# Splitting the low-part evacuation of the transposed attention output, and its handshake with the next pair's score matmuls

A Trainium2 kernel in raw Bass, reviewed for correctness before it was run.

## The reference

~~~python
import numpy as np
import jax
import jax.numpy as jnp
def _softmax(x, axis=-1):
    return jax.nn.softmax(x, axis=axis)
def _gelu(x):
    return jax.nn.gelu(x, approximate=True)
def _silu(x):
    return jax.nn.silu(x)
def _sigmoid(x):
    return jax.nn.sigmoid(x)
def _layernorm(x, axis=-1, eps=1e-05):
    m = jnp.mean(x, axis=axis, keepdims=True)
    v = jnp.var(x, axis=axis, keepdims=True)
    return (x - m) / jnp.sqrt(v + eps)
def _scatter_add(tgt, idx, src, axis=0):
    return tgt.at[idx].add(src)
def _segment_sum(src, seg, n):
    return jax.ops.segment_sum(src, seg, n)
kernel_name = 'mk_seq_postln_d1_jaxref_r8_594410'
def setup_inputs(seed: int=0):
    np.random.seed(seed)
    _w = jnp.asarray
    def _L0_attn_setup():
        import jax, jax.numpy as jnp
        import numpy as np
        B, T, D = (1, 256, 128)
        H, DH, DV, DF = (16, 64, 64, 512)
        EPS_LN = 1e-05
        EPS_DEN = 1e-06
        def _layernorm(x, g, b):
            m = jnp.mean(x, axis=-1, keepdims=True)
            v = jnp.mean((x - m) ** 2, axis=-1, keepdims=True)
            return (x - m) / jnp.sqrt(v + EPS_LN) * g + b
        def _phi(x):
            return jax.nn.elu(x) + 1.0
        def _linear_attention(x, Wq, Wk, Wv, Wo):
            b, t, d = x.shape
            Q = _phi((x @ Wq).reshape(b, t, H, DH)).transpose(0, 2, 1, 3)
            K = _phi((x @ Wk).reshape(b, t, H, DH)).transpose(0, 2, 1, 3)
            V = (x @ Wv).reshape(b, t, H, DV).transpose(0, 2, 1, 3)
            KV = jnp.einsum('bhti,bhtj->bhtij', K, V)
            S = jnp.cumsum(KV, axis=2)
            z = jnp.cumsum(K, axis=2)
            num = jnp.einsum('bhti,bhtij->bhtj', Q, S)
            den = jnp.maximum(jnp.einsum('bhti,bhti->bht', Q, z), EPS_DEN)[..., None]
            out = (num / den).transpose(0, 2, 1, 3).reshape(b, t, H * DV)
            return out @ Wo
        key = jax.random.key(seed)
        ks = jax.random.split(key, 8)
        s = 0.02
        return {'x': jax.random.normal(ks[0], (B, T, D), dtype=jnp.float32), 'ln1_g': jnp.ones((D,), jnp.float32), 'ln1_b': jnp.zeros((D,), jnp.float32), 'Wq': jax.random.normal(ks[1], (D, H * DH), jnp.float32) * s, 'Wk': jax.random.normal(ks[2], (D, H * DH), jnp.float32) * s, 'Wv': jax.random.normal(ks[3], (D, H * DV), jnp.float32) * s, 'Wo': jax.random.normal(ks[4], (H * DV, D), jnp.float32) * s, 'ln2_g': jnp.ones((D,), jnp.float32), 'ln2_b': jnp.zeros((D,), jnp.float32), 'Wf1': jax.random.normal(ks[5], (D, DF), jnp.float32) * s, 'Wf2': jax.random.normal(ks[6], (DF, D), jnp.float32) * s}
    _L0_attn_in = _L0_attn_setup()
    def _L0_ffn_setup():
        import jax, jax.numpy as jnp
        import numpy as np
        B, S, H, F, E, K = (4, 256, 128, 512, 8, 2)
        key = jax.random.key(seed)
        ks = jax.random.split(key, 4)
        sc = lambda d: 1.0 / np.sqrt(d)
        return {'x': jax.random.normal(ks[0], (B, S, H), jnp.float32), 'gate_w': jax.random.normal(ks[1], (H, E), jnp.float32) * sc(H), 'gate_b': jnp.zeros((E,), jnp.float32), 'w1': jax.random.normal(ks[2], (E, H, F), jnp.float32) * sc(H), 'b1': jnp.zeros((E, F), jnp.float32), 'w2': jax.random.normal(ks[3], (E, F, H), jnp.float32) * sc(F), 'b2': jnp.zeros((E, H), jnp.float32)}
    _L0_ffn_in = _L0_ffn_setup()
    _d = {'L0_attn_x': _L0_attn_in['x'], 'L0_attn_ln1_g': _L0_attn_in['ln1_g'], 'L0_attn_ln1_b': _L0_attn_in['ln1_b'], 'L0_attn_Wq': _L0_attn_in['Wq'], 'L0_attn_Wk': _L0_attn_in['Wk'], 'L0_attn_Wv': _L0_attn_in['Wv'], 'L0_attn_Wo': _L0_attn_in['Wo'], 'L0_attn_ln2_g': _L0_attn_in['ln2_g'], 'L0_attn_ln2_b': _L0_attn_in['ln2_b'], 'L0_attn_Wf1': _L0_attn_in['Wf1'], 'L0_attn_Wf2': _L0_attn_in['Wf2'], 'L0_ffn_gate_w': _L0_ffn_in['gate_w'], 'L0_ffn_gate_b': _L0_ffn_in['gate_b'], 'L0_ffn_w1': _L0_ffn_in['w1'], 'L0_ffn_b1': _L0_ffn_in['b1'], 'L0_ffn_w2': _L0_ffn_in['w2'], 'L0_ffn_b2': _L0_ffn_in['b2']}
    _x0 = _d['L0_attn_x']
    _d['L0_attn_x'] = jax.random.normal(jax.random.fold_in(jax.random.key(seed), 1), (8, 512, 128), dtype=_x0.dtype)
    del _x0
    return _d
def reference(L0_attn_x, L0_attn_ln1_g, L0_attn_ln1_b, L0_attn_Wq, L0_attn_Wk, L0_attn_Wv, L0_attn_Wo, L0_attn_ln2_g, L0_attn_ln2_b, L0_attn_Wf1, L0_attn_Wf2, L0_ffn_gate_w, L0_ffn_gate_b, L0_ffn_w1, L0_ffn_b1, L0_ffn_w2, L0_ffn_b2):
    def _L0_attn_ref(x, ln1_g, ln1_b, Wq, Wk, Wv, Wo, ln2_g, ln2_b, Wf1, Wf2):
        import jax, jax.numpy as jnp
        import numpy as np
        B, T, D = (1, 256, 128)
        H, DH, DV, DF = (16, 64, 64, 512)
        EPS_LN = 1e-05
        EPS_DEN = 1e-06
        def _layernorm(x, g, b):
            m = jnp.mean(x, axis=-1, keepdims=True)
            v = jnp.mean((x - m) ** 2, axis=-1, keepdims=True)
            return (x - m) / jnp.sqrt(v + EPS_LN) * g + b
        def _phi(x):
            return jax.nn.elu(x) + 1.0
        def _linear_attention(x, Wq, Wk, Wv, Wo):
            b, t, d = x.shape
            Q = _phi((x @ Wq).reshape(b, t, H, DH)).transpose(0, 2, 1, 3)
            K = _phi((x @ Wk).reshape(b, t, H, DH)).transpose(0, 2, 1, 3)
            V = (x @ Wv).reshape(b, t, H, DV).transpose(0, 2, 1, 3)
            KV = jnp.einsum('bhti,bhtj->bhtij', K, V)
            S = jnp.cumsum(KV, axis=2)
            z = jnp.cumsum(K, axis=2)
            num = jnp.einsum('bhti,bhtij->bhtj', Q, S)
            den = jnp.maximum(jnp.einsum('bhti,bhti->bht', Q, z), EPS_DEN)[..., None]
            out = (num / den).transpose(0, 2, 1, 3).reshape(b, t, H * DV)
            return out @ Wo
        x = x + _linear_attention(_layernorm(x, ln1_g, ln1_b), Wq, Wk, Wv, Wo)
        h = _layernorm(x, ln2_g, ln2_b)
        x = x + jax.nn.gelu(h @ Wf1, approximate=False) @ Wf2
        return x
    def _L0_ffn_ref(x, gate_w, gate_b, w1, b1, w2, b2):
        import jax, jax.numpy as jnp
        import numpy as np
        B, S, H, F, E, K = (4, 256, 128, 512, 8, 2)
        Bb, Ss, Hh = x.shape
        xf = x.reshape(-1, Hh)
        gate = jax.nn.softmax(xf @ gate_w + gate_b)
        topv, topi = jax.lax.top_k(gate, K)
        topv = topv / topv.sum(-1, keepdims=True)
        combine = (jax.nn.one_hot(topi, gate.shape[-1], dtype=xf.dtype) * topv[..., None]).sum(1)
        def body(acc, p):
            w1e, b1e, w2e, b2e, ce = p
            h = jax.nn.relu(xf @ w1e + b1e)
            y = h @ w2e + b2e
            return (acc + y * ce[:, None], None)
        acc0 = jnp.zeros_like(xf)
        out, _ = jax.lax.scan(body, acc0, (w1, b1, w2, b2, combine.T))
        return out.reshape(Bb, Ss, Hh)
    x = L0_attn_x
    x = _layernorm(x + _L0_attn_ref(x, L0_attn_ln1_g, L0_attn_ln1_b, L0_attn_Wq, L0_attn_Wk, L0_attn_Wv, L0_attn_Wo, L0_attn_ln2_g, L0_attn_ln2_b, L0_attn_Wf1, L0_attn_Wf2), axis=-1)
    x = _layernorm(x + _L0_ffn_ref(x, L0_ffn_gate_w, L0_ffn_gate_b, L0_ffn_w1, L0_ffn_b1, L0_ffn_w2, L0_ffn_b2), axis=-1)
    return x
_drawn_inputs = setup_inputs
def setup_inputs(seed=0):
    import zlib
    import numpy as np
    out = dict(_drawn_inputs(seed))
    spreads = {'L0_attn_ln1_g': (1.0, 0.6),
     'L0_attn_ln1_b': (0.0, 0.317),
     'L0_attn_ln2_g': (1.0, 0.587),
     'L0_attn_ln2_b': (0.0, 0.351),
     'L0_ffn_gate_b': (0.0, 0.1),
     'L0_ffn_b1': (0.0, 0.1),
     'L0_ffn_b2': (0.0, 0.1)}
    factors = {'L0_attn_Wq': 66.408, 'L0_attn_Wk': 22.733}
    for name, (base, spread) in spreads.items():
        noise = np.random.default_rng([zlib.crc32(name.encode()), seed]).standard_normal(out[name].shape)
        drawn = base * np.exp(spread * noise) if base else spread * noise
        out[name] = jnp.asarray(drawn.astype(out[name].dtype))
    for name, factor in factors.items():
        out[name] = (out[name] * factor).astype(out[name].dtype)
    return out
~~~

## The kernel before

This version passed the check below.

Parts that the change does not touch are left out, as marked.

~~~python
from contextlib import ExitStack
import concourse.bass as bass
from concourse import mybir
F32 = mybir.dt.float32
F32R = mybir.dt.float32r
BF16 = mybir.dt.bfloat16
U32 = mybir.dt.uint32
I32 = mybir.dt.int32
ALU = mybir.AluOpType
ACT = mybir.ActivationFunctionType
AX = mybir.AxisListType
P = 128
B, T, D = 8, 512, 128
CH = T // P
H, DH = 16, 64
PAIRS = H // 2
DV1 = DH + 1
NF = 4
F = NF * P
E = 8
TOKENS = B * T
EPS_LN = 1e-5
EPS_DEN = 1e-6
WIDE = 2 * P
REGION = TOKENS + WIDE
PAIR_ROWS = 2 * TOKENS
ROW = 132
TILES = 39
RING = 8
YRING = 4
EARLY = 16
DUMMY = TILES - PAIR_ROWS // WIDE
PAD_DEST = PAIR_ROWS
DUMMY_DEST = PAD_DEST + E * WIDE
WORK = 19
RESULTS = DUMMY_DEST + E * WIDE
TWO_ROWS = 2 * T * (B - 2)
SETTLED = TWO_ROWS // WIDE + E - 1
BESIDE = 3
UNITS = [(b, 0, CH) for b in range(B - 2)] + [(b, c, CH // 2) for b in (B - 2, B - 1) for c in (0, CH // 2)]
def build(nc, x_d, ln1_g, ln1_b, wq_d, wk_d, wv_d, wo_d, ln2_g, ln2_b, wf1_d, wf2_d,
          gate_w, gate_b, w1_d, b1_d, w2_d, b2_d, out_d):
    rows_d = nc.dram_tensor("routed_rows", (E * REGION + DUMMY * WIDE, ROW), F32, kind="Internal").ap()
    res_d = nc.dram_tensor("expert_results", (RESULTS, D), F32, kind="Internal").ap()
    x3_d = nc.dram_tensor("moe_input", (TOKENS, D), F32, kind="Internal").ap()
    with ExitStack() as ctx:
        def sb(name, shape, dt=F32):
            return ctx.enter_context(nc.sbuf_tensor(name, shape, dt))
        def sem(name):
            return ctx.enter_context(nc.semaphore(name))
# ... lines 51 to 75 left out
        gT = [sb(f"gT_{k}", [P, NF, T], F32R) for k in ("hi", "lo")]
        oT = [sb(f"oT_{k}", [P, T], F32R) for k in ("hi", "lo")]
        state = sb("state", [P, CH - 1, DV1])
        routed = sb("routed", [P, CH, 2, ROW])
# ... lines 80 to 115 left out
        MS = TOKENS // WIDE
        gt32 = take(E * MS).rearrange("p (e m) -> p e m", e=E)
        REST = TILES - EARLY
        le = take(EARLY * E, ring_end).rearrange("p (t e) -> p t e", e=E)
        assert SETTLED + RING == TILES and spot[0] <= 11 * T
        le2 = take(REST * 2 * E, 12 * T).rearrange("p (t e) -> p t e", e=2 * E)
        assert spot[0] <= 13 * T
# ... lines 123 to 152 left out
        dest = sb("dest", [P, CH, 2])
        cnt = sb("cnt", [P, E])
        start = sb("start", [P, 2 * E + 1])
        cnt6 = sb("cnt6", [P, E])
        step2 = sb("step2", [P, 2 * E])
        nt2 = sb("nt2", [P, 2 * E])
        ntc2 = sb("ntc2", [P, 2 * E])
        low_c = sb("low_c", [P, E])
        high_c = sb("high_c", [P, E])
        nt = sb("nt", [P, E])
        ntc = sb("ntc", [P, E])
        one_e = sb("one_e", [P, 2 * E])
        probe = sb("probe", [P, 2])
        m32 = sb("m32", [P, MS])
        tidx = sb("tidx", [P, TILES])
        en = sb("en", [P, TILES])
        cx = sb("cx", [P, TILES])
        second = sb("second", [P, TILES])
        tile_e = sb("tile_e", [P, TILES], I32)
        tile_r = sb("tile_r", [P, TILES], I32)
        padi = sb("padi", [P, E], U32)
        pcol = sb("pcol", [P, 1])
        padf = sb("padf", [P, 2 * E, 2])
        u_stats = sb("u_stats", [P, len(UNITS), CH, 6])
        u_mv = sb("u_mv", [P, len(UNITS), CH, 2])
        u_ve = sb("u_ve", [P, len(UNITS), CH])
        u_rs = sb("u_rs", [P, len(UNITS), CH])
        u_nmr = sb("u_nmr", [P, len(UNITS), CH])
        def ps(name, n):
            return ctx.enter_context(nc.psum_tensor(name, [P, n * 512], F32))
        bkA, bkB, bkC = (ps(n, 1)[:, :] for n in ("bank_q", "bank_k", "bank_u"))
        sc_banks = ps("banks_sc", 2)[:, :]
        o_banks = ps("banks_o", 2)[:, :]
        bkY = ps("bank_y", 1)[:, :]
        bkE, bkF = sc_banks[:, 0:512], sc_banks[:, 512:1024]
        bkG, bkH = o_banks[:, 0:512], o_banks[:, 512:1024]
        bank = [bkA, bkB, bkC, bkE, bkF, bkG, bkH, bkY]
        ld_stage = [sem(f"ld_stage{n}") for n in range(2)]
        ld_wq, ld_wk, ld_wvo, ld_small, ld_w2_b1, ld_b2 = (
            sem(n) for n in ("ld_wq", "ld_wk", "ld_wvo", "ld_small", "ld_w2_b1", "ld_b2"))
        ld_xln, ld_xres = sem("ld_xln"), sem("ld_xres")
        cst, cst_dve, whi, wlo, w1hi, w1lo = (sem(n) for n in ("cst", "cst_dve", "whi", "wlo", "w1hi", "w1lo"))
        q_mm, k_mm, v_mm, sc_mm, kt_mm, u_mm, o_mm, ot_mm, wo_mm = (
            sem(n) for n in ("q_mm", "k_mm", "v_mm", "sc_mm", "kt_mm", "u_mm", "o_mm", "ot_mm", "wo_mm"))
        q_relu, q_exp, k_relu, k_exp, v_sb, kt_sb, ot_hi, yT_sb = (
            sem(n) for n in ("q_relu", "q_exp", "k_relu", "k_exp", "v_sb", "kt_sb", "ot_hi", "yT_sb"))
        q_phi, k_phi, a_msk, s_part, s_sb, o_den, o_sb, ot_lo = (
            sem(n) for n in ("q_phi", "k_phi", "a_msk", "s_part", "s_sb", "o_den", "o_sb", "ot_lo"))
        ln_st, ln_mv, ln_ve, ln_r, ln_x = ([sem(f"{a}{n}") for n in range(3)]
                                           for a in ("ln_st", "ln_mv", "ln_ve", "ln_r", "ln_x"))
        f1_mm, yt_mm, h2_mm, ff1_mm, ff2_mm, y2_mm, x3_mm, gate_mm, rank_mm = (
            sem(n) for n in ("f1_mm", "yt_mm", "h2_mm", "ff1_mm", "ff2_mm", "y2_mm", "x3_mm", "gate_mm", "rank_mm"))
        h32_sb, h_hi, h_lo, x1_sb, xx_sb, h232_sb, h2_hi, h2_lo, gelu_sb, g_hi, g_lo = (
            sem(n) for n in ("h32_sb", "h_hi", "h_lo", "x1_sb", "xx_sb", "h232_sb", "h2_hi", "h2_lo", "gelu_sb",
                             "g_hi", "g_lo"))
        y2_sb, s3_sb, x3T_sb, lg_sb, lg_st, ex_sb, tp, rk, cnt_sb, rt_sb, dup_sb, x3_st, sct = (
            sem(n) for n in ("y2_sb", "s3_sb", "x3T_sb", "lg_sb", "lg_st", "ex_sb", "tp", "rk", "cnt_sb", "rt_sb", "dup_sb",
                             "x3_st", "sct"))
        plan, nh_set, pads_dmy, dmy_st, pad_st = (sem(n) for n in ("plan", "nh_set", "pads_dmy", "dmy_st", "pad_st"))
        ld_xg = [sem(f"ld_xg{n}") for n in range(RING)]
        res_st = [sem(f"res_st{n}") for n in range(RING)]
        xt_mm, l1_mm, l2_mm, xt_hi, xt_lo, w1_now_hi, w1_now_lo, ht_a, ht_v, yb_sb, yw_sb = (
            sem(n) for n in ("xt_mm", "l1_mm", "l2_mm", "xt_hi", "xt_lo", "w1_now_hi", "w1_now_lo", "ht_a", "ht_v", "yb_sb", "yw_sb"))
        ld_x3 = sem("ld_x3")
        ld_z = [sem(f"ld_z{u}") for u in range(len(UNITS))]
        z_sum, c_sb, c_mm, c_st, c_mv, c_ve, c_r, c_nm, c_out = (
            sem(n) for n in ("z_sum", "c_sb", "c_mm", "c_st", "c_mv", "c_ve", "c_r", "c_nm", "c_out"))
        out_st = sem("out_st")
        def x_of(b):
            return x_d[bass.ds(b, 1), :, :].rearrange("o (c p) d -> p (o c) d", p=P)
        CST_ALL = 14
        PLAN_EARLY = 17
        PLAN_CLASSES = PLAN_EARLY + 5
        PLAN_DONE = PLAN_CLASSES + 18
        HALF = NF // 2
        TP_STEPS = 4
        RK_STEPS = 5
        def applied(u):
            return sum(n for _, _, n in UNITS[:u])
        def apart(eng):
            eng.wait_ge(nh_set, 1)
        block = ctx.enter_context(nc.Block())
        @block.sync
        def _(sp):
            sp.dma_start(xln, x_of(0)).then_inc(ld_xln, 16)
            sp.dma_start(v_aug[:, 0:1024], wq_d).then_inc(ld_wq, 16)
            sp.dma_start(v_aug[:, 1024:2048], wk_d).then_inc(ld_wk, 16)
            sp.dma_start(stage[:, 0, :], wf1_d).then_inc(ld_stage[0], 16)
            sp.dma_start(stage[:, 1, :].rearrange("p (t n) -> p t n", t=NF),
                         wf2_d.rearrange("(t p) n -> p t n", p=P)).then_inc(ld_stage[1], 16)
            def load_xln(b):
                sp.wait_ge(f1_mm, b)
                sp.dma_start(xln, x_of(b)).then_inc(ld_xln, 16)
            def sequence(b):
                if b > 0:
                    sp.wait_ge(xx_sb, b)
                    sp.dma_start(xres, x_of(b)).then_inc(ld_xres, 16)
                if b + 2 < B:
                    load_xln(b + 2)
                if b + 2 < E:
                    sp.wait_ge(w1lo, b + 1)
                    sp.dma_start(stage[:, b % 2, :], w1_d[b + 2]).then_inc(ld_stage[b % 2], 16)
                if b > 0:
                    store_x3(b - 1)
            def store_x3(b):
                sp.wait_ge(ln_x[2], b + 1)
                sp.dma_start(x3_d[bass.ds(b * T, T), :].rearrange("(c p) d -> p c d", p=P),
                             routed[:, :, 0, 0:D]).then_inc(x3_st, 16)
            load_xln(1)
            sp.dma_start(xres, x_of(0)).then_inc(ld_xres, 16)
            sp.wait_ge(wlo, 6)
            for e in range(2):
                sp.dma_start(stage[:, e, :], w1_d[e]).then_inc(ld_stage[e], 16)
            sp.dma_start(w2[:, :].rearrange("p (e t n) -> p e t n", e=E, t=NF),
                         w2_d.rearrange("e (t p) n -> p e t n", p=P)).then_inc(ld_w2_b1, 16)
            sp.dma_start(b1_cols[:, :].rearrange("p (e f) -> p e f", e=E),
                         b1_d.rearrange("e (f p) -> p e f", p=P), allow_slow_non_contiguous=True).then_inc(ld_w2_b1, 16)
            for b in range(B):
                sequence(b)
            def load_tile(t):
                n = t % RING
                at = sp.value_load(tile_r[0:1, t:t + 1], min_val=0, max_val=E * REGION + (DUMMY - 1) * WIDE)
                if t >= RING:
                    sp.wait_ge(res_st[n], 32 * (t // RING))
                sp.dma_start(xg[n], rows_d[bass.ds(at, WIDE), :].rearrange("(p k) w -> p k w", k=2)
                             ).then_inc(ld_xg[n], 16)
            sp.wait_ge(w1lo, E)
            sp.dma_start(b2_rows, b2_d.rearrange("e f -> (e f)").partition_broadcast(P)).then_inc(ld_b2, 16)
            sp.wait_ge(plan, PLAN_EARLY)
# ... lines 282 to 318 left out
        def _(pe):
# ... lines 320 to 325 left out
            ALLT = slice(0, T)
# ... lines 327 to 342 left out
            def otr(g):
                pe.wait_ge(o_sb, g + 1)
                turn(bkF, lambda c: on[:, c, :]).then_inc(ot_mm, 1)
            def wo_acc(g):
                p = g % PAIRS
                pe.wait_ge(ot_lo, g + 1)
                if p == 0 and g > 0:
                    pe.wait_ge(yT_sb, g // PAIRS)
                split3(bkY[:, :], wo, blk(p), oT, ALLT, first=(p == 0), last=(p == PAIRS - 1)).then_inc(wo_mm, 1)
            def y_t(b, out):
                pe.wait_ge(yT_sb, b + 1)
                turn(out, lambda c: colT[:, blk(c)]).then_inc(yt_mm, 1)
            def h2_t(b, out):
                pe.wait_ge(ln_x[1], b + 1)
                turn(out, lambda c: x1[:, c, :]).then_inc(h2_mm, 1)
            def ffn1(b, f, out):
                if f == 0:
                    pe.wait_ge(h2_lo, b + 1)
                split3(out[:, :], wf1, blk(f), h2T, ALLT).then_inc(ff1_mm, 1)
            def ffn2(b, out):
                for f in range(NF):
                    pe.wait_ge(g_lo, b * NF + f + 1)
                    g = [gT[0][:, f, :], gT[1][:, f, :]]
                    mm = split3(out[:, :], wf2, blk(f), g, ALLT, first=(f == 0), last=(f == NF - 1))
                mm.then_inc(ff2_mm, 1)
            def y2_t(b, out):
                pe.wait_ge(y2_sb, b + 1)
                turn(out, lambda c: colT[:, blk(c)]).then_inc(y2_mm, 1)
            def x3_t(b, out):
                pe.wait_ge(ln_x[2], b + 1)
                turn(out, lambda c: routed[:, c, 0, 0:D]).then_inc(x3_mm, 1)
            def gate(b, out):
                pe.wait_ge(x3T_sb, b + 1)
                for c in range(CH):
                    mm = pe.matmul(out[:, blk(c, E)], colT[:, blk(c)], gw[:, :], start=True, stop=True)
                mm.then_inc(gate_mm, 1)
            def ranks(b, out):
                pe.wait_ge(tp, (b + 1) * TP_STEPS)
                flat = chosen[:, :, :].rearrange("p c e -> p (c e)")
                pe.matmul(out[:, 0:CH * E], before[:, :], flat, start=True, stop=False)
                for c in range(1, CH):
                    pe.matmul(out[:, c * E:CH * E], ones_b[:, :], flat[:, 0:(CH - c) * E], start=False,
                              stop=(c == CH - 1))
                for c in range(CH):
                    mm = pe.matmul(out[:, CH * E:(CH + 1) * E], ones_b[:, :], chosen[:, c, :], start=(c == 0),
                                   stop=(c == CH - 1))
                mm.then_inc(rank_mm, 1)
            HEADS = [slice(h * DH, (h + 1) * DH) for h in range(2)]
            def columns(g):
                b, p = g // PAIRS, g % PAIRS
                pe.wait_ge(kt_sb, g + 1)
                pe.wait_ge(v_sb, 2 * CH * b + (CH if p < PAIRS // 2 else 2 * CH))
                for c in range(CH - 1):
                    for h, hs in enumerate(HEADS):
                        mm = pe.matmul(bkC[hs, blk(c, DV1)], ktok[:, c, hs],
                                       va[:, c, 2 * p + h, :], start=True, stop=True)
                mm.then_inc(u_mm, 1)
                pe.wait_ge(a_msk, g + 1)
                for c in range(CH):
                    for h in range(2):
                        for rows in HEADS:
                            pe.matmul((bkG, bkH)[h][rows, blk(c, DV1)], am[h][:, c, rows],
                                      va[:, c, 2 * p + h, :], start=(c == 0), stop=False)
            def across(g):
                cur = g % 2
                pe.wait_ge(s_sb, g + 1)
                for c in range(1, CH):
                    if c == 2 and g + 1 < B * PAIRS:
                        pe.wait_ge(v_sb, min(CH + g + 1, 2 * CH * B))
                    for n, rows in enumerate(HEADS):
                        for h, hs in enumerate(HEADS):
                            mm = pe.matmul((bkG, bkH)[h][rows, blk(c, DV1)], qT[cur][hs, blk(2 * c + n, DH)],
                                           state[hs, c - 1, :], start=False, stop=(c == CH - 1))
                mm.then_inc(o_mm, 1)
            def scores(g):
                cur = g % 2
                for c in range(CH):
                    for n, rows in enumerate(HEADS):
                        for h, hs in enumerate(HEADS):
                            mm = pe.matmul((bkE, bkF)[h][rows, blk(c)], kT[cur][hs, blk(2 * c + n, DH)],
                                           qT[cur][hs, blk(c)], start=True, stop=True)
                mm.then_inc(sc_mm, 1)
            def keys_t(g):
                turn(bkC, lambda c: kT[g % 2][:, blk(c)]).then_inc(kt_mm, 1)
            def a_free(g):
                pe.wait_ge(q_phi, min(g + 2, B * PAIRS))
            def b_free(g):
                pe.wait_ge(k_phi, min(g + 2, B * PAIRS))
            def step(b, p):
                g = b * PAIRS + p
                first, last = b == 0, b == B - 1
                nxt = g + 1 < B * PAIRS
                npar, np_ = (g + 1) // PAIRS % 2, (g + 1) % PAIRS
                if g > 0:
                    columns(g - 1)
                    if p == 2 and not first:
                        a_free(g - 1)
                        y_t(b - 1, bkA)
                    if p == 3 and not last:
                        b_free(g - 1)
                        front_t(b + 1)
                    across(g - 1)
                if g == 0:
                    pe.wait_ge(k_phi, 1)
                if g > 1:
                    pe.wait_ge(ot_lo, g - 1)
                if p == 4 and not first:
                    pe.wait_ge(gelu_sb, b * NF)
                scores(g)
                if p != 3:
                    keys_t(g)
                if not first:
                    if p == 3:
                        h2_t(b - 1, bkC)
                    if p == 5:
                        y2_t(b - 1, bkB)
                    if p == 6:
                        x3_t(b - 1, bkB)
                if p == 1 and g > 1:
                    wo_acc(g - 2)
                if nxt:
                    a_read = {2: [(x1_sb, b)], 5: [(y2_sb, b)], 7: [(lg_sb, b)]}.get(p, [])
                    if p == 0 and b > 1:
                        a_read = [(cnt_sb, b)]
                    for what, count in a_read:
                        if not first:
                            pe.wait_ge(what, count)
                    q_proj(npar, np_)
                if p in (5, 6):
                    wo_acc(g - 2)
                if nxt:
                    if p == 3 and not last:
                        pe.wait_ge(h32_sb, b + 2)
                    b_read = {5: [(s3_sb, b)], 6: [(x3T_sb, b)]}.get(p, [])
                    for what, count in b_read:
                        if not first:
                            pe.wait_ge(what, count)
                    k_proj(npar, np_)
                if g > 1 and p not in (1, 5, 6):
                    wo_acc(g - 2)
                if p == 3:
                    if not first:
                        pe.wait_ge(h232_sb, b)
                    keys_t(g)
                pe.wait_ge(a_msk, g + 1)
                if p < CH:
                    v_proj(b % 2, 1, p)
                elif not last:
                    pe.wait_ge(h_lo, b + 2)
                    v_proj(1 - b % 2, 0, p - CH)
                if g > 0:
                    otr(g - 1)
                if not first:
                    if p == 3:
                        a_free(g)
                        ffn1(b - 1, 0, bkA)
                        b_free(g)
                        ffn1(b - 1, 1, bkB)
                        pe.wait_ge(v_sb, CH + g + 1)
                        ffn1(b - 1, 2, bkE)
                        pe.wait_ge(ot_lo, g)
                        ffn1(b - 1, 3, bkF)
                    if p == 4:
                        a_free(g)
                        ffn2(b - 1, bkA)
                    if p == 6:
                        a_free(g)
                        gate(b - 1, bkA)
                    if p == 7:
                        a_free(g)
# ... lines 513 to 522 left out
            for c in range(CH):
                v_proj(0, 0, c, (bkC, bkE, bkF, bkG)[c])
            pe.wait_ge(v_sb, CH)
            for b in range(B):
                for p in range(PAIRS):
                    step(b, p)
            X, L, Y, R, S = bank[0], bank[2:4], bank[5:7], bank[1], bank[7]
# ... lines 530 to 539 left out
            def layer1(t):
# ... lines 541 to 544 left out
                for f in range(NF):
                    if t >= 1 and f % HALF == 0:
                        pe.wait_ge((ht_a, ht_v)[f // HALF], t)
                    out = L[f // 2][:, blk(f % 2, WIDE)]
# ... lines 549 to 570 left out
            def ffn1_three():
                for f, bk in enumerate((bkF, R, S)):
                    ffn1(b, f, bk)
            def ffn1_last():
                pe.wait_ge(gelu_sb, b * NF + 1)
                ffn1(b, NF - 1, bkF)
            def x3_tail():
                pe.wait_ge(y2_sb, B)
# ... lines 579 to 653 left out
            pe.wait_ge(ld_x3, 16 * B)
            for u, bk in zip(range(BESIDE, len(UNITS)), (bkB, bkY, bkF, bkC, bkE, bkA)):
                unit_sum(u, bk)
            pe.wait_ge(yb_sb, TILES - 1)
            unit_sum(len(UNITS) - 1, bkH)
        @block.scalar
        def _(act):
# ... lines 661 to 694 left out
            def ot_high(g):
                act.wait_ge(ot_mm, g + 1)
                copy(oT[0][:, :], bkF[:, :]).then_inc(ot_hi, 1)
            def ktok_copy(g):
                act.wait_ge(kt_mm, g + 1)
# ... lines 700 to 717 left out
            def step(b, p):
# ... lines 719 to 721 left out
                if not first:
                    if p == 4:
                        gelus(b - 1, range(NF), (bkA, bkB, bkE, bkF))
                        exp_table()
                    if p == 5:
# ... lines 727 to 729 left out
                    if p == 7:
                        gate_exp(b - 1)
                if p == 3 and not last:
                    front_scale(b + 1, True)
                    front_high(b + 1, 1 - b % 2)
                if p != 3:
                    ktok_copy(g)
                if p == 1 and not first:
                    y_copy(b - 1)
                if p == 3 and not first:
                    scale2(b - 1, bkC)
                if nxt:
                    q_exps(g + 1)
                if p == 3 and not first:
                    h2_copy(b - 1)
                if nxt:
# ... lines 746 to 778 left out
            for c in range(CH):
                v_copy(c + 1, 0, c, (bkC, bkE, bkF, bkG)[c])
            for b in range(B):
                for p in range(PAIRS):
                    step(b, p)
            X, L, R, S = bank[0], bank[2:4], bank[1], bank[7]
# ... lines 785 to 851 left out
            weigh(2)
            gelus(b, range(NF - 1), (bkF, R, S))
            rows_hi(5)
            hidden_relu(4)
            gelus(b, (NF - 1,), (bkF,) * NF)
            w1_stage(5)
            w1_stage(6)
# ... lines 859 to 912 left out
            for u in range(1, BESIDE):
                apply(u, range(CH), xc[:, u, :, :])
            for u, bk in zip(range(BESIDE, len(UNITS)), (bkB, bkY, bkF, bkC, bkE, bkA, bkH)):
                apply_bank(u, bk)
        @block.vector
        def _(dve):
            def f32(ap):
                return ap.bitcast(F32)
            def low(out, whole, high):
                return dve.tensor_tensor(out, whole, f32(high), ALU.subtract)
            def ln_stats(k, src, i):
# ... lines 924 to 944 left out
            def front_low(b, par):
                dve.wait_ge(h_hi, b + 1)
                dve.wait_ge(h32_sb, b + 1)
                low(hT[par][1][:, :], h32, hT[par][0][:, :]).then_inc(h_lo, 1)
            def residual1(b, src):
                dve.wait_ge(yt_mm, b + 1)
# ... lines 951 to 958 left out
            def low2(b):
                dve.wait_ge(h2_hi, b + 1)
                dve.wait_ge(h232_sb, b + 1)
                low(h2T[1][:, :], h232, h2T[0][:, :]).then_inc(h2_lo, 1)
            def g_high(b, fs):
                for f in fs:
# ... lines 965 to 967 left out
                dve.wait_ge(y2_mm, b + 1)
                dve.tensor_tensor(xx1, bank_chunks(src), xx1, ALU.add).then_inc(s3_sb, 1)
            def stats2(b):
                dve.wait_ge(s3_sb, b + 1)
                ln_stats(2, xx1, b)
            def norm3(b):
                ln_apply(2, lambda c: routed[:, c, 0, 0:D], xx1, b)
            def logits(b, src):
                dve.wait_ge(gate_mm, b + 1)
                dve.tensor_tensor(lg[:, :, :], src[:, 0:CH * E].rearrange("p (c e) -> p c e", c=CH),
                                  gb[:, :].unsqueeze(1).broadcast_to([P, CH, E]), ALU.add
                                  ).then_inc(lg_sb, 1)
                dve.wait_ge(lg_sb, b + 1)
                dve.tensor_reduce(lmax[:, :], lg[:, :, :], AX.X, ALU.max).then_inc(lg_st, 1)
                dve.wait_ge(lg_st, 2 * b + 1)
                dve.tensor_tensor(lg[:, :, :], lg[:, :, :], lmax[:, :].unsqueeze(2).broadcast_to([P, CH, E]),
                                  ALU.subtract).then_inc(lg_st, 1)
            def top2(b):
                apart(dve)
                dve.wait_ge(ex_sb, b + 1)
                for c in range(CH):
                    ins = dve.max(top[:, c, :], pe_[:, c, :])
                ins.then_inc(tp, 1)
                apart(dve)
                dve.wait_ge(tp, TP_STEPS * b + 1)
                for c in range(CH):
                    ins = dve.max_index(topi[:, c, :], top[:, c, :], pe_[:, c, :])
                dve.tensor_tensor(wsum[:, :], top[:, :, 0], top[:, :, 1], ALU.add).then_inc(tp, 1)
                dve.wait_ge(tp, TP_STEPS * b + 2)
                dve.reciprocal(wsum[:, :], wsum[:, :])
                for k in range(2):
                    ins = dve.tensor_tensor(onehot[:, k, :, :],
                                            topi[:, :, k:k + 1].broadcast_to([P, CH, E]),
                                            iota_e[:, :].unsqueeze(1).broadcast_to([P, CH, E]), ALU.is_equal)
                ins.then_inc(tp, 1)
                dve.wait_ge(tp, TP_STEPS * b + 3)
                dve.tensor_tensor(routed[:, :, :, D + 1], top[:, :, 0:2],
                                  wsum[:, :].unsqueeze(2).broadcast_to([P, CH, 2]), ALU.mult)
                dve.tensor_tensor(chosen[:, :, :], onehot[:, 0, :, :], onehot[:, 1, :, :], ALU.add).then_inc(tp, 1)
            def place(b, src):
                dve.wait_ge(rank_mm, b + 1)
                dve.tensor_tensor(rank[:, :, :], src[:, 0:CH * E].rearrange("p (c e) -> p c e", c=CH),
                                  base[:, :].unsqueeze(1).broadcast_to([P, CH, E]), ALU.add).then_inc(rk, 1)
                dve.tensor_copy(routed[:, :, :, D].bitcast(U32), dest[:, :, :]).then_inc(rk, 1)
                dve.wait_ge(rk, RK_STEPS * b + 1)
                dve.tensor_tensor(base[:, :], src[:, CH * E:(CH + 1) * E], base[:, :], ALU.add).then_inc(cnt_sb, 1)
                dve.tensor_tensor(prod[:, :, :, :], onehot[:, :, :, :],
                                  rank[:, :, :].unsqueeze(1).broadcast_to([P, 2, CH, E]), ALU.mult).then_inc(rk, 1)
                dve.wait_ge(rk, RK_STEPS * b + 2)
                dve.tensor_scalar(dest[:, :, :], dest[:, :, :], float(2 * T), None, ALU.add).then_inc(rk, 1)
                dve.wait_ge(rk, RK_STEPS * b + 3)
                dve.tensor_reduce(slot_f[:, :, :], prod[:, :, :, :], AX.X, ALU.add).then_inc(rk, 1)
                dve.wait_ge(rk, RK_STEPS * b + 5)
                dve.tensor_copy(slot[:, :, :], slot_f[:, :, :]).then_inc(rt_sb, 1)
            def phi(out, pre, e):
                return dve.scalar_tensor_tensor(out=out, in0=pre[:, :], scalar=0.0, in1=e, op0=ALU.max, op1=ALU.add)
            def q_phis(g, gp):
                dve.wait_ge(q_exp, g + 1)
                phi(qT[gp], bkA, e_q).then_inc(q_phi, 1)
            def k_phis(g, gp):
                dve.wait_ge(k_exp, g + 1)
                phi(kT[gp], bkB, e_k).then_inc(k_phi, 1)
            def ot_low(g):
                dve.wait_ge(ot_hi, g + 1)
                low(oT[1][:, :], bkF[:, :], oT[0][:, :]).then_inc(ot_lo, 1)
            def mask(g):
                dve.wait_ge(sc_mm, g + 1)
                dve.tensor_tensor(am_all, sc_banks.rearrange("p (x s) -> p x s", s=P),
                                  causal[:, :].unsqueeze(1).broadcast_to([P, 2 * CH, P]), ALU.mult).then_inc(a_msk, 1)
            def normalise(g):
                dve.wait_ge(o_mm, g + 1)
                o4 = o_banks.rearrange("p (h x) -> p h x", h=2)[:, :, 0:CH * DV1].rearrange(
                    "p h (c j) -> p h c j", c=CH)
                den4 = den[:, :].rearrange("p (h c) -> p h c", h=2)
                dve.tensor_scalar(den4, o4[:, :, :, DH], EPS_DEN, None, ALU.max).then_inc(o_den, 1)
                dve.wait_ge(o_den, 2 * g + 1)
                dve.reciprocal(rden[:, :], den[:, :]).then_inc(o_den, 1)
                dve.wait_ge(o_den, 2 * g + 2)
                dve.tensor_tensor(on.rearrange("p c (h j) -> p h c j", h=2), o4[:, :, :, 0:DH],
                                  rden[:, :].rearrange("p (h c) -> p h c", h=2).unsqueeze(3).broadcast_to(
                                      [P, 2, CH, DH]), ALU.mult).then_inc(o_sb, 1)
            def states(g):
                dve.wait_ge(u_mm, g + 1)
                for c in range(CH - 1):
                    u = bkC[:, c * DV1:(c + 1) * DV1]
                    if c == 0:
                        ins = dve.tensor_copy(state[:, 0, :], u)
                    else:
                        ins = dve.tensor_tensor(state[:, c, :], u, state[:, c - 1, :], ALU.add)
                    if c < CH - 2:
                        ins.then_inc(s_part, 1)
                        dve.wait_ge(s_part, 2 * g + c + 1)
                ins.then_inc(s_sb, 1)
            def w1_low(e):
                dve.wait_ge(w1hi, e + 1)
                low(w1[1][:, e * F:(e + 1) * F], stage[:, e % 2, :], w1[0][:, e * F:(e + 1) * F]).then_inc(w1lo, 1)
            def step(b, p):
                g = b * PAIRS + p
                first, last = b == 0, b == B - 1
                nxt = g + 1 < B * PAIRS
                if g > 0:
                    states(g - 1)
                if g > 1 and p != 4:
                    ot_low(g - 2)
                if not first:
                    if p == 0 and b > 1:
                        place(b - 2, bkA)
                    if p == 2:
                        residual1(b - 1, bkA)
                    if p == 3:
                        norm2(b - 1)
                    if p == 4:
                        g_high(b - 1, (0, 1))
                    if p == 6:
                        norm3(b - 1)
                    if p == 7:
                        logits(b - 1, bkA)
                if g > 0:
                    normalise(g - 1)
                mask(g)
                if not first:
                    if p == 5:
                        residual2(b - 1, bkB)
                        stats2(b - 1)
                    if p == 7:
                        top2(b - 1)
                    if p == 2:
                        stats1(b - 1)
                    if p == 4:
                        g_high(b - 1, (2, 3))
                if p == 1 and not last:
                    front_apply(b + 1)
                if nxt:
                    q_phis(g + 1, (g + 1) % 2)
                if p == 3 and not first:
                    low2(b - 1)
                if nxt:
                    k_phis(g + 1, (g + 1) % 2)
                if p == 3 and not last:
                    front_low(b + 1, 1 - b % 2)
                if p == 3:
                    ot_low(g - 1)
                if p == 4:
                    w1_low(b)
                    if b + 2 < B:
                        front_stats(b + 2)
                if p == 0 and first:
                    front_stats(1)
                if p == 4 and last:
                    plan_early()
            planned = [0]
# ... lines 1119 to 1181 left out
            for n, w in enumerate((wq, wk)):
                dve.wait_ge(whi, n + 1)
                low(w[1][:, :], v_aug[:, n * 1024:(n + 1) * 1024], w[0][:, :]).then_inc(wlo, 1)
                if n == 0:
                    front_low(0, 0)
            dve.wait_ge(cst, CST_ALL)
            dve.tensor_scalar(base[:, :], iota_e[:, :], float(REGION), None, ALU.mult)
            for n, w in ((2, wv), (3, wo)):
                dve.wait_ge(whi, n + 1)
                low(w[1][:, :], v_aug[:, n * 1024:(n + 1) * 1024], w[0][:, :]).then_inc(wlo, 1)
            dve.wait_ge(wlo, 4)
            dve.memset(va[:, :, :, DH:DV1], 1.0).then_inc(cst_dve, 1)
            q_phis(0, 0)
            k_phis(0, 0)
            for n, w in enumerate((wf1, wf2)):
                dve.wait_ge(whi, n + 5)
                low(w[1][:, :], stage[:, n, :], w[0][:, :]).then_inc(wlo, 1)
            dve.wait_ge(dmy_st, 16)
            for b in range(B):
                for p in range(PAIRS):
                    step(b, p)
            X, L, Y, R, S = bank[0], bank[2:4], bank[5:7], bank[1], bank[7]
# ... lines 1204 to 1206 left out
            def rows_lo(t):
                dve.wait_ge(xt_hi, t + 1)
                low(xT[t % 2][1][:, :], X[:, 0:WIDE], xT[t % 2][0][:, :]).then_inc(xt_lo, 1)
            def w1_stage(t):
                if t >= 2:
# ... lines 1212 to 1231 left out
            def g_parts(f):
                dve.wait_ge(gelu_sb, b * NF + f + 1)
                dve.tensor_copy(gT[0][:, f, :], g32[f]).then_inc(g_hi, 1)
                dve.wait_ge(g_hi, b * NF + f + 1)
                low(gT[1][:, f, :], g32[f], gT[0][:, f, :]).then_inc(g_lo, 1)
            def residual2_tail():
                residual2(b, S)
# ... lines 1239 to 1360 left out
            stats_rows(2)
            for u, bk in zip(range(BESIDE, len(UNITS)), (bkB, bkY, bkF, bkC, bkE, bkA, bkH)):
                stats_bank(u, bk)
        @block.gpsimd
# ... lines 1365 to 1502 left out
_INS = ["L0_attn_x", "L0_attn_ln1_g", "L0_attn_ln1_b", "L0_attn_Wq", "L0_attn_Wk", "L0_attn_Wv", "L0_attn_Wo",
        "L0_attn_ln2_g", "L0_attn_ln2_b", "L0_attn_Wf1", "L0_attn_Wf2", "L0_ffn_gate_w", "L0_ffn_gate_b",
        "L0_ffn_w1", "L0_ffn_b1", "L0_ffn_w2", "L0_ffn_b2"]
def kernel(**inputs):
# ... lines 1507 to 1511 left out
    for name in _INS:
        a = np.ascontiguousarray(inputs[name])
        arrays[f"in_{name}"] = a
        args.append(nc.dram_tensor(f"in_{name}", a.shape, mybir.dt.from_np(a.dtype), kind="ExternalInput").ap())
    args.append(nc.dram_tensor("out", (B, T, D), F32, kind="ExternalOutput").ap())
# ... lines 1517 to 1520 left out
~~~

## The change

The score matmuls of a head pair reuse the bank from which VectorE computes the low part of an earlier pair's transposed output, so TensorE had to wait for that whole subtraction. `ot_low` is now done in two 256-column halves, and the new semaphore `ot_lo_half` counts the first. TensorE starts score chunks 0 and 1, which use columns 0 to 255, after the first half. It waits for `ot_lo` only before chunk 2, so score work overlaps the rest of the evacuation.

~~~diff
--- before.py
+++ after.py
@@ -213,8 +213,9 @@
         res_st = [sem(f"res_st{n}") for n in range(RING)]
         xt_mm, l1_mm, l2_mm, xt_hi, xt_lo, w1_now_hi, w1_now_lo, ht_a, ht_v, yb_sb, yw_sb = (
             sem(n) for n in ("xt_mm", "l1_mm", "l2_mm", "xt_hi", "xt_lo", "w1_now_hi", "w1_now_lo", "ht_a", "ht_v", "yb_sb", "yw_sb"))
         ld_x3 = sem("ld_x3")
+        ot_lo_half = sem("ot_lo_half")
         ld_z = [sem(f"ld_z{u}") for u in range(len(UNITS))]
         z_sum, c_sb, c_mm, c_st, c_mv, c_ve, c_r, c_nm, c_out = (
             sem(n) for n in ("z_sum", "c_sb", "c_mm", "c_st", "c_mv", "c_ve", "c_r", "c_nm", "c_out"))
         out_st = sem("out_st")
@@ -416,8 +417,10 @@
                 mm.then_inc(o_mm, 1)
             def scores(g):
                 cur = g % 2
                 for c in range(CH):
+                    if c == 2 and g > 1:
+                        pe.wait_ge(ot_lo, g - 1)
                     for n, rows in enumerate(HEADS):
                         for h, hs in enumerate(HEADS):
                             mm = pe.matmul((bkE, bkF)[h][rows, blk(c)], kT[cur][hs, blk(2 * c + n, DH)],
                                            qT[cur][hs, blk(c)], start=True, stop=True)
@@ -444,9 +447,9 @@
                     across(g - 1)
                 if g == 0:
                     pe.wait_ge(k_phi, 1)
                 if g > 1:
-                    pe.wait_ge(ot_lo, g - 1)
+                    pe.wait_ge(ot_lo_half, g - 1)
                 if p == 4 and not first:
                     pe.wait_ge(gelu_sb, b * NF)
                 scores(g)
                 if p != 3:
@@ -1028,9 +1031,10 @@
                 dve.wait_ge(k_exp, g + 1)
                 phi(kT[gp], bkB, e_k).then_inc(k_phi, 1)
             def ot_low(g):
                 dve.wait_ge(ot_hi, g + 1)
-                low(oT[1][:, :], bkF[:, :], oT[0][:, :]).then_inc(ot_lo, 1)
+                low(oT[1][:, 0:256], bkF[:, 0:256], oT[0][:, 0:256]).then_inc(ot_lo_half, 1)
+                low(oT[1][:, 256:512], bkF[:, 256:512], oT[0][:, 256:512]).then_inc(ot_lo, 1)
             def mask(g):
                 dve.wait_ge(sc_mm, g + 1)
                 dve.tensor_tensor(am_all, sc_banks.rearrange("p (x s) -> p x s", s=P),
                                   causal[:, :].unsqueeze(1).broadcast_to([P, 2 * CH, P]), ALU.mult).then_inc(a_msk, 1)
~~~

## The check

The check is the build for the chip, then a run in the instruction-level simulator with its race detector on. The run must end, and the outputs must be finite and agree with the reference within bounds. The ways it can end:

A. it passes
B. a data race: two accesses to the same memory (SBUF, PSUM or DRAM) that nothing orders, a PSUM bank conflict among them
C. a semaphore race: a wait that different increments can meet, or an increment or clear that is not ordered with a wait and can change what the wait sees
D. deadlock or hang: instructions wait on each other for ever, whether the build finds the cycle, the simulator stops, or the run times out
E. NaN or inf turns up in an output or on the way
F. wrong values: finite, but they differ from the reference by more than the check allows
G. a read of memory that was never written or still holds another tile's data, or an access out of bounds
H. the build refuses the kernel: no space, an operand or instruction that the hardware rules do not allow, or a check of the builder such as low-precision accumulation
I. the chip stops the program with an error

## The review, before the run

**Bank F: the changed hand-over (least trust).**
`otr(g)` transposes into `bkF`. ScalarE copies the bank to `oT[0]`, and `ot_low(g)` then reads `bkF` on VectorE. `scores` reuses `bkE` and `bkF` through `(bkE, bkF)[h][rows, blk(c)]`.

Before the change, `pe.wait_ge(ot_lo, g - 1)` stood ahead of every score matmul, so VectorE had left the bank. Now only `ot_lo_half` stands there, and `ot_lo` is awaited at `if c == 2 and g > 1`.

By address the halves are disjoint. Chunks 0 and 1 write columns 0–255, while the second `low` reads `bkF[:, 256:512]`. By bank they are not. `ps("banks_sc", 2)` gives 512 fp32 columns per bank, so all of `bkF` is one 2 KiB bank.

In chunks 0 and 1, h = 1 writes `bkF` four times, on rows 0–63 and 64–127, so on all four quadrants. The second `low` reads all 128 partitions of that bank. The Trainium skill's PSUM page says a TensorE write and a VectorE read of one bank and quadrant at the same time collide even at disjoint columns, and that guarding must be by bank rather than by address.

**Does anything else order the two?** Take g = 2 (b = 0, p = 2).
- VectorE runs `states(1)`, `ot_low(0)` as two halves, `normalise(1)`, then `mask(2)`.
- TensorE runs `columns(1)`, `across(1)`, the `ot_lo_half >= 1` wait, then `scores(2)`.
- `across(1)` waits for `s_sb >= 2`, which `states(1)` raises before `ot_low(0)`.
- The `v_sb` wait in `across` counts ScalarE copies of V, not this read.
- `columns(1)` waits for `a_msk >= 2`, raised by `mask(1)` in the previous step.
- `wo_acc(0)` waits for `ot_lo >= 1`, but is issued after `scores(2)`.

So the second half of `ot_low(0)` and the first four `bkF` matmuls of `scores(2)` are unordered.

At p = 4 they are ordered. `ot_low(g-2)` ran at the end of the p = 3 step, ahead of the `states(g-1)` that `across` waits for. The other steps from g = 2 on are exposed.

Twelve or more matmuls of `across` stand between `s_sb` and the scores, so the two may often miss each other in time. Timing is not an order, and a detector that works from semaphores will see the pair.

**Contrast with the rest of the kernel.** `ot_low` itself waits for `ot_hi`, so ScalarE has left the bank before VectorE reads it. `layer1` waits for `ht_a` and `ht_v` separately, but each guards its own bank, `L[0]` or `L[1]`. The visible code hands PSUM over by whole bank; the new split does not.

**Semaphore counts.** `ot_lo` still rises once per g, from the second half. `ot_lo_half` also rises once per g. Both waits use g − 1, which equals the number of `ot_low` calls for pairs 0 to g − 2. Safe.

**Other readers of `ot_lo`.** `wo_acc` waits for g + 1 and reads all of `oT[1]`. The increment sits on the later of two in-order VectorE instructions, the same pattern as `onehot` in `top2`. `ffn1(b - 1, 3, bkF)` still waits for the full `ot_lo`. Safe.

**Deadlock.** The second half needs nothing from TensorE beyond what the first needed, so the wait inside `scores` is always met. Safe.

**Slices and space.** Columns 0–255 and 256–511 cover all T = 512. One more semaphore brings the visible ones to about 140, against the 256 on the core, of which some are reserved. Safe.

**Numerics and stale data.** The arithmetic per element is unchanged. `start=True` clears written bits over the bank but not the data, so the unread columns keep their values. By address alone the values would be right.

Chances: A 8%, B 87%, C 1%, D 1%, E 0.5%, F 1%, G 0.5%, H 0.5%, I 0.5%.

Forecast: B

## The result

The version failed with a data race.

~~~text
PsumBankConflict: PSUM bank conflict (core 0): PE WRITE(banks_sc) and the earlier DVE READ(banks_sc) both use PSUM bank 4, partitions 0-31, and nothing orders them: the earlier instruction is DVE instruction #56 and engine PE is only synchronized with DVE instructions through #55. Two engines may not access one 2048-byte PSUM bank within the same 32-partition quadrant at the same time, reads included and whether or not their bytes overlap (here partitions 0-127 on DVE and 0-63 on PE): the bank is one single-ported RAM per partition and the hardware does not arbitrate. On trn2 the NEFF runs to completion and NRT reports TRAINIUM_NC_ERROR_TYPE_PSUM_COLLISION (NRT_EXEC_COMPLETED_WITH_ERR, code 1004), a colliding read can return corrupted data and a colliding Activation or DVE write is mostly dropped; measured for every pairing of a PE write, an Activation read or write and a DVE read or write in one block, clean across quadrants and across banks. Order the two with a semaphore wait, or put them on different banks. (neuron-cc's scheduler fences such pairs, in a pass concourse does not run; Tile serializes the accesses to each PSUM bank.)
Prior Instruction I-12059 : DVE TensorTensor out=[dt.float32r@oT_lo_set+256:[[512, 128], [1, 256]]] in=[dt.float32@banks_sc_set+768:[[1024, 128], [1, 256]], dt.float32@oT_hi_set+256:[[512, 128], [1, 256]]] op=AluOpType.subtract  update:S[ot_lo]++1
Current Instruction I-1034 :  PE Matmult out=[dt.float32@banks_sc_set+512:[[1024, 64], [1, 128]]] in=[dt.float32@work_set+622592:[[9728, 64], [1, 128]], dt.float32@work_set+623616:[[9728, 64], [1, 64]]] start_tensor_calc=True stop_tensor_calc=True tile_size=(64, 64) tile_position=(64, 0) 
~~~

## Why

**The lines.** `ot_low(g)` now evacuates `bkF` in two VectorE instructions. The first reads `bkF[:, 0:256]` and increments `ot_lo_half`. The second reads `bkF[:, 256:512]` and increments `ot_lo`.

On TensorE, the wait ahead of `scores(g)` became `pe.wait_ge(ot_lo_half, g - 1)`. The wait on `ot_lo` moved inside, behind `if c == 2 and g > 1:`. Chunks 0 and 1 therefore run after the first half only.

**The two instructions in the message.** The earlier one is a VectorE subtract that reads `banks_sc_set+768` over 256 columns and updates `ot_lo`. Offset 768 is column 256 of the second bank, since `bkF` is `sc_banks[:, 512:1024]`. This is the second half of `ot_low`.

The later one is a matmul that writes 64 partitions and 128 columns at `banks_sc_set+512`. That is `bkF`, rows 0–63, columns 0–127: chunk c = 0, n = 0, h = 1. The `tile_position=(64, 0)` agrees with `hs` being 64–127. It is the first `bkF` matmul of a `scores` call, two chunks ahead of the `ot_lo` wait.

**Why nothing orders them.** The message says PE is synchronized with DVE "through #55" and the reader is #56. In `ot_low` the two `low` calls are adjacent, so #55 is the first half, the one `ot_lo_half` reports.

The columns are disjoint, 0–127 against 256–511. The bank is the same, and the write's partitions 0–63 lie within the read's 0–127. The checker's rule is per bank and 32-partition quadrant, "whether or not their bytes overlap". With the PSUM tensors declared as `bank_q`, `bank_k`, `bank_u`, `banks_sc`, the second bank of `banks_sc` is number 4, as the message prints.

**What the split buys.** TensorE gains only when it reaches `scores` before the second half has ended. That is exactly when its chunk 0 and 1 matmuls with h = 1 may write the bank under that read. Only the h = 0 matmuls, into `bkE`, could safely overlap this read.

**Repair (none is shown; not run).** The smallest is to put `pe.wait_ge(ot_lo, g - 1)` back in place of `pe.wait_ge(ot_lo_half, g - 1)` before `scores(g)`. It waits on the increment carried by the very instruction in the message, so it cures the conflict rather than hiding it. The version before, which passed, had this wait there.

The wait at c = 2 is then redundant and `ot_lo_half` has no waiter. Splitting `ot_low` then breaks no order in the lines shown, but it buys nothing and adds a VectorE instruction, so the whole change can go.

A form that keeps some overlap would issue all h = 0 matmuls, into `bkE`, first and wait for `ot_lo` before the first h = 1 matmul (not run). It depends on what else guards `bkE`, including the bank `v_proj` uses, and those lines are left out.

**Not settled.** The message does not name the pair g. By the code the guard first applies at g = 2, and from there on the lines shown give another order only at p = 4. Whether other conflicts would follow this first one is not shown.

## On a chip

It can, when the two instructions overlap in time: the message and the Trainium skill's PSUM page both say the hardware does not arbitrate, the run completes with code 1004, and the colliding read can return wrong data, which here would land in `oT[1]`. How often they overlap on a chip is not shown, but the change saves time on `bkF` only by letting them do so.

## The review in hindsight

The review was right on letter and cause. The deciding step was "By address the halves are disjoint. … By bank they are not", taken from the 512-column size of a bank, together with the count that h = 1 of chunks 0 and 1 already writes `bkF`.

It then closed the other possible orderings one at a time: `s_sb` is raised by `states` before `ot_low`, `a_msk` comes from the previous step, and `wo_acc` waits for `ot_lo` only after `scores`. The message confirms that result for the pair it reports, with PE synchronized only through the instruction before the reader.

Its remark that the two "may often miss each other in time" was not worked out. It does not weigh that a TensorE actually held at `ot_lo_half` is released at the end of the first half, with the second read next in VectorE's order. The forecast did not rest on that remark.

## What to carry to other kernels

When a PSUM evacuation is split so that the next writer can start sooner, check the hand-over by bank and 32-partition quadrant, not by column range. When the split is by columns, a semaphore on the first part does not free the bank in the quadrants that a later part still reads. To overlap, put the early work in another bank or another quadrant, check what else uses that place, and find which matmul first touches the shared bank before placing the wait.
